# A change to a kernel

A Trainium2 kernel in raw Bass. Each change is traced through the code before it is run; then its result is given, and at the end why.

## The inputs

The reference program's inputs, by name, type and shape:

~~~text
L0_attn_x: float32 [8, 512, 128]
L0_attn_wavelengths: float32 [128]
L0_attn_phase_bias: float32 [128]
L0_attn_Wq: float32 [128, 128]
L0_attn_bq: float32 [128]
L0_attn_Wk: float32 [128, 128]
L0_attn_bk: float32 [128]
L0_attn_Wv: float32 [128, 128]
L0_attn_bv: float32 [128]
L0_attn_Wo: float32 [128, 128]
L0_attn_bo: float32 [128]
L0_ffn_gate_w: float32 [8, 128]
L0_ffn_expert_w: float32 [8, 128, 128]
L1_attn_W_in: float32 [128, 512]
L1_attn_K_conv: float32 [4, 1, 256]
L1_attn_b_conv: float32 [256]
L1_attn_W_x: float32 [128, 96]
L1_attn_W_dt: float32 [64, 256]
L1_attn_b_dt: float32 [256]
L1_attn_A_log: float32 [256, 16]
L1_attn_D: float32 [256]
L1_attn_W_out: float32 [256, 128]
L1_attn_b_out: float32 [128]
L1_ffn_sim_matrix: float32 [128, 16]
L1_ffn_gates: float32 [16]
L1_ffn_q_proj: float32 [16, 128, 64]
L1_ffn_k_proj: float32 [16, 128, 64]
L1_ffn_v_proj: float32 [16, 128, 64]
L1_ffn_o_proj: float32 [16, 64, 128]
~~~

## The kernel

This version passes the check below. Parts that the changes do not touch are left out, as marked.

~~~python
from contextlib import ExitStack
import math
import numpy as np
import concourse.bass as bass
from concourse import mybir
F32 = mybir.dt.float32
BF16 = mybir.dt.bfloat16
ALU = mybir.AluOpType
ACT = mybir.ActivationFunctionType
AX = mybir.AxisListType.X
P = 128
NB = 8
L = 512
NT = L // P
E1 = 8
E2 = 16
HD = 64
NS = 16
DI = 256
NH = DI // P
DR = 64
W3 = 96
EPS = 1e-5
TINY = 1e-24
LOW = -3.0e38
ROUND = 1.5 * 2.0 ** 23
TURN = float(np.nextafter(np.float32(2 * math.pi), np.float32(0)))
HEAD = 64
LEAD = 3
RING = 4
def seen(count):
    return count + HEAD
PAIRS = E2 // 2
UNIT = E2 + PAIRS
AHEAD = 2
def experts_at(r, b):
    base = 2 * NB * E1 + r * NB * UNIT
    return base + (b * UNIT - PAIRS if b else 0)
def pairs_at(r, b):
    return experts_at(r, b + 1) + (E2 if b < NB - 1 else 0)
def clock_of(i):
    return i if i < E2 else i + PAIRS if i < UNIT * NB - PAIRS else i + UNIT
def unit_at(u):
    b, e = divmod(u, UNIT)
    if e < E2:
        return u - (PAIRS if b else 0) if 0 <= b < NB else None
    return (u - PAIRS if b < NB else u - UNIT) if 1 <= b <= NB else None
CLOCK = range(-UNIT, UNIT * (NB + 1) + 16)
SLOTS = 8
GSLOTS = 16
LOOK = 5
def expert_before(r, m):
    r, m = divmod(r * NB * E2 + m - SLOTS, NB * E2)
    return experts_at(r, m // E2) + m % E2 + 1
def due(gens, u):
    for steps, start, at in gens:
        if u - start in at:
            next(steps)
def by_clock(front, first, front_at, back, back_at):
    return [(back(b), UNIT * b, back_at) for b in range(NB)] + [(front(b), UNIT * (b - 1), front_at) for b in range(first, NB)]
GROUP = 4
GT = GROUP * NT
FFN = NB * E1
HALF = GROUP * E1
FFN_CLOCK = range(-HALF, FFN + 4)
def ffn_clock(front, first, front_at, *more):
    return [(front(G), HALF * (G - 1), front_at) for G in range(first, NB // GROUP)] + list(more)
def norm_at(g):
    return g - NB * (1 if g < 2 * NB else 2 if g < 4 * NB else 3)
def ln_at(g):
    return g - NB * (1 if g < 2 * NB else 2)
UNITS = NH * NS
ALL = NB * UNITS
ON_POOL = (2, 5, 8, 11, 14)
HRING = 8
DRING = 6
# ... lines 77 to 79 left out
FRONT_IN = {"xT": 7, "dlt": 7, "conv0": 2, "conv1": 2, "z0": 2, "z1": 7, "res0": 2, "res1": 7, "out": 7}
FIRST_IN = {7: 1, 2: 4}
SCAN_CLOCK = range(-UNITS - 16, ALL + 12)
def on_pool(k):
    return k % UNITS // NH in ON_POOL
def products(k, pool):
    return sum(on_pool(i) == pool for i in range(k))
def states_on_dve(s):
    return s - states_on_pool(s)
def states_on_pool(s):
    return sum(i % NS in ON_POOL for i in range(s))
def sum_at(k):
    return max(k + (6 if on_pool(k) else 3), k // UNITS * UNITS + 7)
SUM_ORDER = sorted(range(ALL), key=lambda k: (sum_at(k), k))
SUM_RANK = {k: i + 1 for i, k in enumerate(SUM_ORDER)}
TURNS = sorted([(UNITS * (b - 1) + at, name, b) for b in range(NB) for name, at in (SECOND7 if b == 1 else FRONT7).items()]
# ... lines 96 to 101 left out
def sums_of(b, h):
    return max(SUM_RANK[b * UNITS + NH * s + h] for s in range(NS))
def on_clock(front, front_at, second_at, back=None, back_at=()):
    return ([(back(b), UNITS * (b + 1), back_at) for b in range(NB)] if back else []) + [
        (front(b), UNITS * (b - 1), second_at if b == 1 else front_at) for b in range(1, NB)]
def step(steps, slot, at):
    if slot in at:
        next(steps, None)
def finish(steps):
    for _ in steps:
        pass
def overlapped(front, main):
    finish(front(0, 0))
    for b in range(NB):
        main(b, b % 2, front(b + 1, 1 - b % 2) if b + 1 < NB else iter(()))
class Chain:
    def __init__(self, eng, sem):
        self.eng, self.sem, self.done = eng, sem, 0
    def link(self, instruction):
        instruction.then_inc(self.sem, 1)
        self.done += 1
        self.eng.wait_ge(self.sem, self.done)
def macaron(nc, x, wl, phase, WqT, bq, WkT, bk, Wv, bv, WoT, bo, gateT, expT, W_in, K_conv, b_conv, W_x,
            W_dt, b_dt, A_log, D, W_out, b_out, sim, gates, wqkv, wo2, out):
    with ExitStack() as ctx:
        def sb(name, shape, dt=F32):
            return ctx.enter_context(nc.sbuf_tensor(name, shape, dt))
        progress = []
        def sem(name):
            s = ctx.enter_context(nc.semaphore(name))
            progress.append(s)
            return s
        def plain(name):
            return ctx.enter_context(nc.semaphore(name))
        xs = sb("xs", [P, NB * L])
        ident = sb("ident", [P, P])
        identb = sb("identb", [P, P], BF16)
        ones = sb("ones", [P, P])
        half_neg = sb("half_neg", [P, E2])
        causal = sb("causal", [P, P], BF16)
        pick32 = sb("pick32", [W3, 32])
        pick = sb("pick", [W3, 32, P], BF16)
        pick2 = sb("pick2", [W3, E2 // 2, 2, HD], BF16)
        rev = sb("rev", [P, NT, E2])
        wq_sb, wk_sb, wv_sb, wo_sb = (sb(n, [P, P]) for n in ("wq_sb", "wk_sb", "wv_sb", "wo_sb"))
        wvo = sb("wvo", [P, P])
        brow = sb("brow", [P, P])
        bo_row = sb("bo_row", [P, P])
        bv_wide = sb("bv_wide", [P, P])
        cols = sb("cols", [P, 8])
        turn = sb("turn", [P, 4])
        gate_sb = sb("gate_sb", [P, E1])
        exp_sb = sb("exp_sb", [P, E1, P])
        sim_sb = sb("sim_sb", [P, E2])
        simn = sb("simn", [P, E2])
        simq = sb("simq", [P, E2])
        sig = sb("sig", [P, E2])
        wqkv_sb = sb("wqkv_sb", [P, E2, 3 * HD])
        wo2_sb = sb("wo2_sb", [P, E2 // 2, P])
        win_sb = sb("win_sb", [P, 2 * DI])
        wx_sb = sb("wx_sb", [P, DR + 2 * NS])
        wdt_sb = sb("wdt_sb", [DR + 1, DI])
        wout_sb = sb("wout_sb", [P, NH, P])
        kc = sb("kc", [P, NH, 4])
        wcv = sb("wcv", [P, 4, DI])
        bias_rows = sb("bias_rows", [3, P + DI])
        bias3 = sb("bias3", [3, P + DI], BF16)
        bout3 = sb("bout3", [3, L], BF16)
        ones3 = sb("ones3", [3, L], BF16)
        Dmat = sb("Dmat", [P, NH, P])
        D_sb = sb("D_sb", [P, NH])
        A = sb("A", [P, NH, NS])
        stats = sb("stats", [P, NT * 6])
        mv = sb("mv", [P, NT, 2])
        ve = sb("ve", [P, NT])
        rstd = sb("rstd", [P, NT])
        nsq = sb("nsq", [P, NT])
        invn = sb("invn", [P, NT])
        xn = sb("xn", [P, NT, P])
        xnT = [sb(f"xnT{i}", [P, L]) for i in range(2)]
        lg, eq, pos, oh1, oh2, wts, rem = (sb(n, [P, NT, E2]) for n in ("lg", "eq", "pos", "oh1", "oh2", "wts", "rem"))
        m1, m2, p1, den, anyon = (sb(n, [P, NT]) for n in ("m1", "m2", "p1", "den", "anyon"))
        ex = sb("ex", [P, NT, E2])
        w3 = sb("w3", [P, NT, W3], BF16)
        wT3 = [sb(f"wT3{i}", [W3, L], BF16) for i in range(3)]
        rev8 = sb("rev8", [P, GT, E1])
        gstats = sb("gstats", [P, GT * 6])
        gmv = sb("gmv", [P, GT, 2])
        gve, grstd, gnmr, gm1, gm2, gp1, gden, gex = (sb(n, [P, GT]) for n in ("gve", "grstd", "gnmr", "gm1", "gm2", "gp1", "gden", "gex"))
        glg, geq, gpos, goh1, goh2, gwts, grem = (sb(n, [P, GT, E1]) for n in ("glg", "geq", "gpos", "goh1", "goh2", "gwts", "grem"))
        grows = sb("grows", [P, P])
        xe = [sb(f"xe{i}", [P, L]) for i in range(RING)]
        both = sb("both", [P, 16, L])
        trn = [both[:, i, :] for i in range(2)]
        whole = [both[:, 2 + i, :] for i in range(2)]
        frac = both[:, 4:8, :]
        feat = both[:, 8:12, :]
        PT = both[:, 12:16, :]
        gxT = [both[:, b, :] for b in range(NB)]
        vext = sb("vext", [P, NT, P + 2])
        rden = sb("rden", [P, NT])
        qk_sb = sb("qk_sb", [P, NT, P])
        v2 = sb("v2", [P, NT, 2, HD])
        qT = sb("qT", [HD, L])
        kT = sb("kT", [HD, L])
        smax = sb("smax", [P, NT])
        nmax = sb("nmax", [P, NT])
        dens = sb("dens", [P, NT])
        prob = [sb(f"prob{i}", [P, L]) for i in range(2)]
        prT = [sb(f"prT{i}", [P, L]) for i in range(2)]
        at2 = sb("at2", [P, L])
        xpad = sb("xpad", [P, L + 4])
        rstd_s, nmr_s = (sb(n, [P, NB, NT]) for n in ("rstd_s", "nmr_s"))
        th = sb("th", [P, L])
        thr = sb("thr", [P, L])
        u2 = [sb(f"u2{i}", [P, NH, L]) for i in range(2)]
        g2 = [sb(f"g2{i}", [P, NH, L]) for i in range(2)]
        dlt = sb("dlt", [DR + 1, L])
        az = sb("az", [P, L])
        ez = sb("ez", [P, L])
        lz = sb("lz", [P, L])
        dt_ = [sb(f"dt{i}", [P, NH, L]) for i in range(2)]
        du = [sb(f"du{i}", [P, NH, L]) for i in range(2)]
        less = sb("less", [64, 32], BF16)
        Bs = prob + prT
        dB = [both[:, i, :] for i in range(DRING)]
        hc = [both[:, DRING + i, :] for i in range(HRING)]
        yg = both[:, DRING + HRING:16, :]
        wide = [t[:, h, :] for t in dt_ + du for h in range(NH)]
        w_rows = nc.dram_tensor("w_rows", [2 * NB, E2, L], F32).ap()
        rows_sb = [t[0:E2, :] for t in (th, thr)]
        gwide = [t[:, h, :] for t in dt_ + du + g2 + u2 for h in range(NH)]
        g_dram = nc.dram_tensor("g_dram", [2 * NB, E1, L], F32).ap()
        bc_dram = nc.dram_tensor("bc_dram", [NB, 2 * NS, L], F32).ap()
        bc_rows = xnT[0][0:2 * NS, :]
        hs = [sb(f"hs{i}", [P, L]) for i in range(HRING - RING)] + xe
        bcT3 = wT3
        xn_early = [t[:].rearrange("p (j c) -> p j c", j=NT) for t in hs[0:GROUP]]
        gxT_late = [t[:] for t in (prob[1], prT[0], prT[1], at2)] + gxT[GROUP:]
        Cs = [at2[:], qk_sb[:].rearrange("p j c -> p (j c)")]
        xn_odd = prob[0][:].rearrange("p (j c) -> p j c", j=NT)
        bias_rest, bias_part, bias_own = (t[0:3, 0:P + DI] for t in (az, ez, lz))
        taps = both[:, 8:10, :]
        tap_rows = [hs[0], hs[1]]
        bank = [ctx.enter_context(nc.psum_tensor(f"bank{i}", [P, L], F32)) for i in range(8)]
        decay = [bank[0], bank[6]]
        def front_bank(name, b):
            return bank[FRONT_IN[name] if b or name == "out" else FIRST_IN[FRONT_IN[name]]]
        C_bank = [bank[3], bank[1]]
        x_in = [plain(f"x_in{i}") for i in range(2)]
        w_ffn = plain("w_ffn")
        w_in = plain("w_in")
        set_pool, set_dve, set_pe, set_act = (plain(n) for n in ("set_pool", "set_dve", "set_pe", "set_act"))
        chain_dve = plain("chain_dve")
        chain_pool = plain("chain_pool")
        layer_done = plain("layer_done")
        stored = plain("stored")
        rows_out = plain("rows_out")
        g_out = plain("g_out")
        gwide_in = [plain(f"gwide_in{i}") for i in range(GSLOTS)]
        gT_ps, gT_sb = sem("gT_ps"), sem("gT_sb")
        bc_out = plain("bc_out")
        B_in = [plain(f"B_in{i}") for i in range(RING)]
        C_in = [plain(f"C_in{i}") for i in range(2)]
        rows_ps, rows_made = sem("rows_ps"), sem("rows_made")
        wide_in = [plain(f"wide_in{i}") for i in range(SLOTS)]
        gvar_made, grstd_made, gnmr_made, gex_in, gex_out, gw3_made = (
            sem(n) for n in ("gvar_made", "grstd_made", "gnmr_made", "gex_in", "gex_out", "gw3_made"))
        ln_var = sem("ln_var")
        ln_rstd = sem("ln_rstd")
        sc_var, sc_rstd = sem("sc_var"), sem("sc_rstd")
        xn_made = sem("xn_made")
        xT_ps = sem("xT_ps")
        xT_sb = sem("xT_sb")
        gxn_made, gxT_ps, gxT_sb = sem("gxn_made"), sem("gxT_ps"), sem("gxT_sb")
        nsq_made = sem("nsq_made")
        invn_made = sem("invn_made")
        lg_ps = sem("lg_ps")
        w3_made = sem("w3_made")
        wT_ps = sem("wT_ps")
        wT_sb = sem("wT_sb")
        bc_ps = sem("bc_ps")
        xe_made = sem("xe_made")
        xe_used = sem("xe_used")
        acc_ps = sem("acc_ps")
        acc_used = sem("acc_used")
        ex_in = sem("ex_in")
        ex_out = sem("ex_out")
        qk_ps, turn_used, frac_made, feat_made, v_ps, v_made, s_ps, p_made = (
            sem(n) for n in ("qk_ps", "turn_used", "frac_made", "feat_made", "v_ps", "v_made", "s_ps", "p_made"))
        qkv_sb, qkT_ps, qkT_sb, sc_ps, nmax_made, prob_made, pT_ps, pT_sb, at_ps, at_sb = (
            sem(n) for n in ("qkv_sb", "qkT_ps", "qkT_sb", "sc_ps", "nmax_made", "prob_made", "pT_ps", "pT_sb", "at_ps", "at_sb"))
        nmr_made, bank7_ps, part_ps, dlt_sb, g_made, th_made, thr_made, u_made, Du_done, ez_made, ln_made, dt_made, gates_made, \
            bcT_sb, C_ps, dA_made, dB_made, h_made, hc_dve, hc_pool, hc_used, yg_made = (
                sem(n) for n in ("nmr_made", "bank7_ps", "part_ps", "dlt_sb", "g_made", "th_made", "thr_made", "u_made", "Du_done", "ez_made",
                                 "ln_made", "dt_made", "gates_made", "bcT_sb", "C_ps",
                                 "dA_made", "dB_made", "h_made", "hc_dve", "hc_pool", "hc_used", "yg_made"))
        loads = [
            (wq_sb[:], WqT), (wk_sb[:], WkT), (wv_sb[:], Wv), (wo_sb[:], WoT),
            (cols[:, 0:1], wl.unsqueeze(1)), (cols[:, 1:2], phase.unsqueeze(1)), (cols[:, 2:3], bq.unsqueeze(1)),
            (cols[:, 3:4], bk.unsqueeze(1)), (cols[:, 4:5], bv.unsqueeze(1)),
            (bo_row[:], bo.unsqueeze(0).to_broadcast([P, P])),
            (bias_rows[:, 0:P], b_out.unsqueeze(0).to_broadcast([3, P])),
            (bias_rows[:, P:P + DI], b_conv.unsqueeze(0).to_broadcast([3, DI])),
            (sig[:], gates.unsqueeze(0).to_broadcast([P, E2])),
# ... lines 307 to 313 left out
        LOADED = 16 * len(loads)
        xr = x.rearrange("b (j p) c -> b p j c", p=P)
        outr = out.rearrange("b (j p) c -> b p j c", p=P)
        def tile(b, j):
            return xs[:, bass.ds(b * L + j * P, P)]
        def seq(b):
            return xs[:, bass.ds(b * L, L)]
        def layer_end(eng, layer):
            eng.drain().then_inc(layer_done, 1)
            eng.wait_ge(layer_done, 4 * (layer + 1))
# ... lines 324 to 326 left out
            def load_x(b):
                sp.dma_start(xs[:, b * L:(b + 1) * L].rearrange("p (j c) -> p j c", j=NT), xr[b]).then_inc(x_in[b // GROUP], 16)
            for b in range(GROUP):
                load_x(b)
            for dst, src in ffn_loads:
                sp.dma_start(dst, src).then_inc(w_ffn, 16)
            for s in progress:
                sp.sem_inc(s, HEAD)
            for b in range(GROUP, NB):
                load_x(b)
            with nc.allow_non_contiguous_dma(reason="small vectors, one element to a partition"):
                for dst, src in loads:
                    sp.dma_start(dst, src).then_inc(w_in, 16)
            def store(b):
                sp.wait_ge(acc_used, seen(5 * NB + b + 1))
                sp.dma_start(outr[b], xs[:, b * L:(b + 1) * L].rearrange("p (j c) -> p j c", j=NT)).then_inc(stored, 16)
            def rows_to_dram(r, b):
                sp.wait_ge(rows_made, seen(r * NB + b + 1))
                sp.dma_start(w_rows[r * NB + b], rows_sb[b % 2]).then_inc(rows_out, 16)
            def widen(r, m):
                n = r * NB * E2 + m
                c, e = divmod(m, E2)
                if e == 0:
                    sp.wait_ge(rows_out, 16 * (r * NB + c + 1))
                if n >= SLOTS:
                    sp.wait_ge(xe_made, seen(expert_before(r, m)))
                else:
                    sp.wait_ge(xe_made, seen(2 * FFN - GSLOTS + n + 1))
                sp.dma_start(wide[n % SLOTS], w_rows[r * NB + c, e:e + 1, :].to_broadcast([P, L])).then_inc(wide_in[n % SLOTS], 16)
            def bc_to_dram(b):
                sp.wait_ge(dlt_sb, seen(2 * (b + 1)))
                sp.dma_start(bc_dram[b], bc_rows).then_inc(bc_out, 16)
            def widen_B(s):
                b, e = divmod(s, NS)
                if e == 0:
                    sp.wait_ge(bc_out, 16 * (b + 1))
                if s == 0:
                    sp.wait_ge(at_ps, seen(NT * NB))
                if s >= RING:
                    sp.wait_ge(dB_made, seen(NH * (s + 1 - RING)))
                sp.dma_start(Bs[s % RING][:], bc_dram[b, e:e + 1, :].to_broadcast([P, L])).then_inc(B_in[s % RING], 16)
            def widen_C(s):
                b, e = divmod(s, NS)
                n = states_on_pool(s)
                if n >= 2:
                    sp.wait_ge(hc_pool, seen(NH * (n - 1)))
                else:
                    sp.wait_ge(xe_made, seen(2 * FFN + NB * UNIT))
                sp.dma_start(Cs[n % 2], bc_dram[b, NS + e:NS + e + 1, :].to_broadcast([P, L])).then_inc(C_in[n % 2], 16)
            def scan():
                bc_to_dram(0)
                for U in SCAN_CLOCK:
                    if U == 5:
                        bc_to_dram(1)
                    if (U + 4) % UNITS == 0 and 2 <= (U + 4) // UNITS + 1 < NB:
                        bc_to_dram((U + 4) // UNITS + 1)
                    if U % 2 and 0 <= (U + 9) // 2 < NB * NS:
                        widen_B((U + 9) // 2)
                    if U % 2 == 0 and 0 <= (U + 6) // 2 < NB * NS and (U + 6) // 2 % NS in ON_POOL:
                        widen_C((U + 6) // 2)
            def ffn(r):
                for n in range(r * FFN, (r + 1) * FFN):
                    b, e = divmod(n, E1)
                    if b % GROUP == 0 and e == 0:
                        sp.wait_ge(gT_sb, seen(b // GROUP + 1))
                        for q in range(GROUP):
                            sp.dma_start(g_dram[b + q].rearrange("e (j t) -> j e t", j=NT), grows[q * NT * E1:(q + 1) * NT * E1, :]).then_inc(g_out, 16)
                    if e == 0:
                        sp.wait_ge(g_out, 16 * (b // GROUP + 1) * GROUP)
                    if n >= GSLOTS:
                        sp.wait_ge(xe_made, seen(n + 1 - GSLOTS))
                    sp.dma_start(gwide[n % GSLOTS], g_dram[b, e:e + 1, :].to_broadcast([P, L])).then_inc(gwide_in[n % GSLOTS], 16)
            ffn(0)
            ffn(1)
            for r in range(2):
                if r:
                    scan()
                sent = 0
                for u in CLOCK:
                    if (u - 18) % UNIT == 0 and 0 <= (u - 18) // UNIT + 1 < NB:
                        rows_to_dram(r, (u - 18) // UNIT + 1)
                    while sent < NB * E2 and sent // E2 * UNIT + sent % E2 <= u + LOOK:
                        widen(r, sent)
                        sent += 1
                    if r and (u - 4) % UNIT == 0 and 0 <= (u - 4) // UNIT - 2 < NB - 1:
                        store((u - 4) // UNIT - 2)
            store(NB - 1)
            sp.wait_ge(stored, 16 * NB)
        @block.gpsimd
        def _(pool):
            chain = Chain(pool, chain_pool)
            chain.link(pool.memset(ident[:], 0.0))
            pool.affine_select(out=ident[:], in_=ident[:], compare_op=ALU.not_equal, fill=1.0, base=0,
                               pattern=[[-1, P]], channel_multiplier=1).then_inc(set_pool, 1)
            chain.link(pool.memset(half_neg[:], -0.5))
            chain.link(pool.memset(pick32[:], 0.0))
            for part in range(3):
                chain.link(pool.affine_select(out=pick32[:], in_=pick32[:], compare_op=ALU.not_equal, fill=1.0,
                                              base=-32 * part, pattern=[[-1, 32]], channel_multiplier=1))
            chain.link(pool.iota(rev8[:], pattern=[[0, GT], [-1, E1]], base=E2, channel_multiplier=0,
                                 allow_small_or_imprecise_dtypes=True))
            pool.memset(w3[:], 0.0).then_inc(set_pool, 1)
            def rest_of_constants():
                chain.link(pool.memset(ones[:], 1.0))
                chain.link(pool.memset(causal[:], 0.0))
                chain.link(pool.affine_select(out=causal[:], in_=causal[:], compare_op=ALU.is_ge, fill=LOW, base=0,
                                              pattern=[[-1, P]], channel_multiplier=1))
                chain.link(pool.iota(rev[:], pattern=[[0, NT], [-1, E2]], base=E2, channel_multiplier=0,
                                     allow_small_or_imprecise_dtypes=True))
                for m in (xpad[:, 0:1], xpad[:, L + 1:L + 4]):
                    chain.link(pool.memset(m, 0.0))
                chain.link(pool.memset(ones3[:], 1.0))
                chain.link(pool.memset(dlt[DR:DR + 1, :], 1.0))
                pool.memset(vext[:, :, P:P + 2], 1.0).then_inc(set_pool, 1)
                pool.wait_ge(w_in, LOADED)
                pool.tensor_copy(taps.rearrange("p a c -> p (a c)").rearrange("p (k c) -> p k c", c=P),
                                 kc[:].rearrange("p h k -> p (h k)").unsqueeze(2).to_broadcast([P, NH * 4, P])).then_inc(set_pool, 1)
                pool.wait_ge(set_dve, 4)
                pool.tensor_tensor(simn[:], simq[:], half_neg[:], ALU.pow).then_inc(set_pool, 1)
                pool.wait_ge(set_act, 5)
                scan_weights()
            def group_rstd(r, G):
                pool.wait_ge(gvar_made, seen(r * 2 + G + 1))
                pool.tensor_tensor(grstd[:], gve[:], half_neg[:, 0:GT], ALU.pow).then_inc(grstd_made, 1)
            def rstd_of(g):
                pool.wait_ge(ln_var, seen(norm_at(g) + 1))
                pool.tensor_tensor(rstd[:], ve[:], half_neg[:, 0:NT], ALU.pow).then_inc(ln_rstd, 1)
            def invn_of(n):
                pool.wait_ge(nsq_made, seen(n + 1))
                pool.tensor_tensor(invn[:], nsq[:], half_neg[:, 0:NT], ALU.pow).then_inc(invn_made, 1)
            def scan_rstd(b):
                pool.wait_ge(sc_var, seen(b + 1))
                pool.tensor_tensor(rstd_s[:, b, :], ve[:], half_neg[:, 0:NT], ALU.pow).then_inc(sc_rstd, 1)
            def norms(layer):
                for b in range(1 if layer == 3 else 0, NB):
                    if layer == 1 and b == NB - 2:
                        group_rstd(1, 0)
                    rstd_of(layer * NB + b)
                    if layer in (3, 5):
                        invn_of((layer // 4) * NB + b)
                    if layer == 3 and b >= LEAD:
                        scan_rstd(b - LEAD)
                if layer == 3:
                    for b in range(NB - LEAD, NB):
                        if b == NB - 1:
                            finish(scan(4, early=True))
                        scan_rstd(b)
            def scan(layer, early=False):
                def front(b):
                    for h in range(NH):
                        pool.wait_ge(dt_made, seen(NH * b + h + 1))
                        pool.wait_ge(u_made, seen(NH * b + h + 1))
                        pool.tensor_tensor(du[b % 2][:, h, :], dt_[b % 2][:, h, :], u2[b % 2][:, h, :], ALU.mult).then_inc(gates_made, 1)
                        yield
                if early:
                    return front(0)
                def dB_of(k):
                    b, s, h = k // UNITS, k // NH, k % NH
                    if k % UNITS < NH:
                        pool.wait_ge(gates_made, seen(NH * b + h + 1))
                    pool.wait_ge(B_in[s % RING], 16 * (s // RING + 1))
                    if k >= DRING:
                        pool.wait_ge(h_made, seen(k + 1 - DRING))
                    pool.tensor_tensor(dB[k % DRING], du[b % 2][:, h, :], Bs[s % RING][:], ALU.mult).then_inc(dB_made, 1)
                def times_C(k):
                    n = states_on_pool(k // NH)
                    pool.wait_ge(C_in[n % 2], 16 * (n // 2 + 1))
                    pool.wait_ge(h_made, seen(k + 1))
                    if k >= HRING:
                        pool.wait_ge(hc_used, seen(SUM_RANK[k - HRING]))
                    pool.tensor_tensor(hc[k % HRING], hs[k % HRING][:], Cs[n % 2], ALU.mult).then_inc(hc_pool, 1)
                steps = on_clock(front, (15, 18), (17, 19))
                for U in SCAN_CLOCK:
                    if 0 <= U + 3 < ALL:
                        dB_of(U + 3)
                    for k in (U - 4, U - 3):
                        if 0 <= k < ALL and on_pool(k) and U == k + 3 + k % NH:
                            times_C(k)
                    due(steps, U)
            def scan_weights():
                for k in range(4):
                    pool.tensor_tensor(wcv[:, k, :], win_sb[:, 0:DI], tap_rows[k // 2][:, (k % 2) * DI:(k % 2 + 1) * DI], ALU.mult)
                pool.tensor_tensor(Dmat[:], ident[:].unsqueeze(1).to_broadcast([P, NH, P]), D_sb[:].unsqueeze(2).to_broadcast([P, NH, P]), ALU.mult)
                link = chain.link
                link(pool.tensor_copy(bias3[:], bias_rows[:]))
                link(pool.tensor_tensor(bias_rest, bias_rows[:], bias3[:], ALU.subtract))
                link(pool.tensor_tensor(bias_own, bias3[:], ident[0:3, 0:1].to_broadcast([3, P + DI]), ALU.mult))
                for part in (1, 2):
                    link(pool.tensor_copy(bias3[:], bias_rest))
                    link(pool.tensor_tensor(bias_rest, bias_rest, bias3[:], ALU.subtract))
                    link(pool.tensor_tensor(bias_part, bias3[:], ident[0:3, part:part + 1].to_broadcast([3, P + DI]), ALU.mult))
                    link(pool.tensor_tensor(bias_own, bias_own, bias_part, ALU.add))
                link(pool.tensor_copy(bias3[:], bias_own))
                link(pool.tensor_copy(bout3[:].rearrange("p (j c) -> p j c", j=NT), bias3[:, 0:P].unsqueeze(1).to_broadcast([3, NT, P])))
            for layer in range(6):
                if layer in (0, 2):
                    for G in range(1 if layer == 2 else 0, NB // GROUP):
                        group_rstd(layer // 2, G)
                    if layer == 0:
                        rest_of_constants()
                    else:
                        rstd_of(3 * NB)
                        invn_of(0)
                elif layer == 4:
                    scan(layer)
                else:
                    norms(layer)
                layer_end(pool, layer)
        @block.scalar
        def _(act):
            act.preload_act_table_set("exp_and_others")
            def xT_copy(g, par, reader=None, count=None, ps=0):
                act.wait_ge(xT_ps, seen(ln_at(g) + 1))
                if reader is not None:
                    act.wait_ge(reader, seen(count))
                act.activation(xnT[par][:], bank[ps][:], ACT.Copy).then_inc(xT_sb, 1)
            def ffn(layer, r, early=False):
                def front(G):
                    def normed(s):
                        act.wait_ge(gnmr_made, seen(2 * r + G + 1))
                        if not early:
                            act.wait_ge(gxT_ps, seen(r * NB + GROUP * G + s - 1))
                        to = xn_early[s] if early else xn_odd if s % 2 else xn
                        for j in range(NT):
                            k = NT * s + j
                            act.activation(to[:, j, :], tile(GROUP * G + s, j), ACT.Identity,
                                           bias=gnmr[:, k:k + 1], scale=grstd[:, k:k + 1]).then_inc(gxn_made, 1)
                    def turned(s):
                        b = GROUP * G + s
                        act.wait_ge(gxT_ps, seen(r * NB + b + 1))
                        act.activation((gxT_late if layer == 2 else gxT)[b], bank[0][:], ACT.Copy).then_inc(gxT_sb, 1)
                    ahead = GROUP if early else 2
                    for s in range(GROUP + ahead):
                        if s >= ahead:
                            turned(s - ahead)
                        if s < GROUP:
                            normed(s)
                        yield
                    act.wait_ge(gex_in, seen(2 * r + G + 1))
                    act.activation(gex[:], gm2[:], ACT.Exp).then_inc(gex_out, 1)
                    yield
                    act.wait_ge(gT_ps, seen(2 * r + G + 1))
                    act.wait_ge(g_out, 16 * GROUP * (2 * r + G))
                    act.activation(grows[:], bank[4 if early else 1][:, 0:P], ACT.Copy).then_inc(gT_sb, 1)
                    yield
                if early:
                    return front(0)
                def prep():
                    act.wait_ge(w_in, LOADED)
                    act.activation(sig[:], sig[:], ACT.Exp, scale=-1.0).then_inc(set_act, 1)
                    act.activation(A[:], A[:], ACT.Exp).then_inc(set_act, 1)
                    act.wait_ge(set_pe, 1)
                    act.activation(wvo[:], bank[0][:, 0:P], ACT.Copy).then_inc(set_act, 1)
                    yield
                    act.wait_ge(set_pe, 4)
                    for k in range(2):
                        act.activation(tap_rows[k][:], bank[4 + k][:], ACT.Copy).then_inc(set_act, 1)
                    yield
                steps = ffn_clock(front, 1 if layer == 2 else 0, (6, 7, 8, 9, 10, 11, 17, 21), (prep(), HALF, (4, 10)) if layer == 0 else (routed(3, 0, early=True), HALF, (7, 17, 21, 25)))
                for u in FFN_CLOCK:
                    due(steps, u)
            def attention(layer):
                def front(b, par):
                    xT_copy(layer * NB + b, par, v_ps, b - 1)
                    yield
                    act.wait_ge(s_ps, seen(NT * b))
                    for k in range(4):
                        act.wait_ge(frac_made, seen(4 * b + k + 1))
                        act.activation(feat[:, k, :], frac[:, k, :], ACT.Sin, scale=TURN).then_inc(feat_made, 1)
                    yield
                group = ffn(2, 1, early=True)
                def main(b, par, ahead):
                    act.wait_ge(acc_ps, seen(b))
                    for k in range(NT):
                        act.wait_ge(s_ps, seen(NT * b + k + 1))
                        act.activation(PT[:, k, :], bank[2 + k % 2][:], ACT.Exp, scale=1.0 / math.sqrt(P)).then_inc(p_made, 1)
                        step(ahead, k, (0,))
                        if 2 <= NT * (b - NB + 3) + k < 2 + 2 * GROUP:
                            next(group)
                    finish(ahead)
                overlapped(front, main)
                finish(group)
            def routed(layer, r, early=False):
                def front(b):
                    n = r * NB + b
                    act.wait_ge(xe_made, seen(experts_at(r, b - 2) + E2 if b > 1 else 0))
                    xT_copy(layer * NB + b, b % 2, ps=1)
                    yield
                    act.wait_ge(ex_in, seen(n + 1))
                    act.activation(ex[:], lg[:], ACT.Exp).then_inc(ex_out, 1)
                    yield
                    act.wait_ge(rows_ps, seen(n + 1))
                    if n > 1:
                        act.wait_ge(rows_out, 16 * (n - 1))
                    act.activation(rows_sb[b % 2], bank[1][0:E2, :], ACT.Copy).then_inc(rows_made, 1)
                    yield
                    act.wait_ge(wT_ps, seen(n + 1))
                    act.wait_ge(bc_ps, seen(PAIRS * max(0, n - 2)))
                    act.activation(wT3[b % 3][:], bank[1][0:W3, 0:L // 2].bitcast(BF16), ACT.Copy).then_inc(wT_sb, 1)
                    yield
                if early:
                    return front(0)
                def back(b):
                    n = r * NB + b
                    act.wait_ge(qkT_ps, seen(n + 1))
                    act.activation(qT[:], bank[0][0:HD, :], ACT.Copy).then_inc(qkT_sb, 1)
                    act.activation(kT[:], bank[0][HD:P, :], ACT.Copy).then_inc(qkT_sb, 1)
                    yield
                    for t in range(NT):
                        w = (t + 1) * P
                        act.wait_ge(nmax_made, seen(NT * n + t + 1))
                        act.wait_ge(pT_ps, seen(NT * n + t - 1))
                        act.activation(prob[t % 2][:, 0:w], bank[6][:, 0:w], ACT.Exp, bias=nmax[:, t:t + 1],
                                       scale=HD ** -0.5, accum_out=dens[:, t:t + 1]).then_inc(prob_made, 1)
                        yield
                        act.wait_ge(pT_ps, seen(NT * n + t + 1))
                        act.wait_ge(at_ps, seen(NT * n + t - 1))
                        act.activation(prT[t % 2][:, 0:w], bank[0][:, 0:w], ACT.Copy).then_inc(pT_sb, 1)
                        yield
                    act.wait_ge(at_ps, seen(NT * (n + 1)))
                    act.activation(at2[:], bank[7][:], ACT.Copy).then_inc(at_sb, 1)
                    yield
                def qkv_copies(b):
                    act.wait_ge(xe_used, seen(experts_at(r, b) + E2))
                    for h in range(2):
                        qkv = bank[4 + h][:, 0:2 * 3 * HD].rearrange("p (j c) -> p j c", j=2)
                        act.activation(qk_sb[:, 2 * h:2 * h + 2, :], qkv[:, :, 0:P], ACT.Copy).then_inc(qkv_sb, 1)
                        for d in range(2):
                            act.activation(v2[:, 2 * h:2 * h + 2, d, :], qkv[:, :, P:3 * HD], ACT.Copy).then_inc(qkv_sb, 1)
                steps = by_clock(front, 1 if layer == 3 else 0, (6, 14, 17, 19), back, (18, 22, 23, 25, 26, 28, 29, 31, 32, 34))
                if layer == 3:
                    steps.append((scan(4, early=True), UNIT * (NB - 1), (10, 14, 20, 21, 24, 27, 30, 33, 34, 35, 36, 38, 41)))
                for u in CLOCK:
                    if u % UNIT == E2 and 0 <= u < UNIT * NB:
                        qkv_copies(u // UNIT)
                    due(steps, u)
            def scan(layer, early=False):
                def front(b):
                    g, par = layer * NB + b, b % 2
                    act.wait_ge(nmr_made, seen(b + 1))
                    act.wait_ge(xT_ps, seen(ln_at(g)))
                    for j in range(NT):
                        act.activation(xn[:, j, :], tile(b, j), ACT.Identity, bias=nmr_s[:, b, j:j + 1], scale=rstd_s[:, b, j:j + 1]).then_inc(xn_made, 1)
                    yield
                    act.wait_ge(xT_ps, seen(ln_at(g) + 1))
                    act.activation(xpad[:, 1:L + 1], front_bank("xT", b)[:], ACT.Copy).then_inc(xT_sb, 1)
                    yield
                    def tanh_u(h):
                        act.wait_ge(bank7_ps, seen(IN7[f"conv{h}", b]))
                        act.wait_ge(u_made, seen(NH * b + h))
                        act.activation(th[:], front_bank(f"conv{h}", b)[:], ACT.Tanh, scale=0.5).then_inc(th_made, 1)
                    if b == 0:
                        act.preload_act_table_set("exp_and_others")
                        act.wait_ge(xe_made, seen(experts_at(0, NB - 2) + E2))
                        act.wait_ge(bc_ps, seen(PAIRS * (NB - 1)))
                        act.wait_ge(rows_out, 16 * NB)
                    act.wait_ge(bank7_ps, seen(IN7["dlt", b]))
                    if b >= 3:
                        act.wait_ge(C_ps, seen(states_on_dve(NS * (b - 2))))
                    act.activation(bcT3[b % 3][0:32, :], front_bank("dlt", b)[DR:W3, :], ACT.Copy).then_inc(bcT_sb, 1)
                    act.activation(dlt[0:DR, :], front_bank("dlt", b)[0:DR, :], ACT.Copy).then_inc(dlt_sb, 1)
                    if b:
                        act.wait_ge(bc_out, 16 * b)
                    act.activation(bc_rows, front_bank("dlt", b)[DR:W3, :], ACT.Copy).then_inc(dlt_sb, 1)
                    yield
                    tanh_u(0)
                    yield
                    for part in (1, 2):
                        act.wait_ge(part_ps, seen(2 * b + part))
                        act.activation(bcT3[b % 3][32 * part:32 * (part + 1), :], front_bank("dlt", b)[0:32, :], ACT.Copy).then_inc(bcT_sb, 1)
                        yield
                    tanh_u(1)
                    yield
                    act.preload_act_table_set("natural_log_exp_and_others")
                    for h in range(NH):
                        n = 2 * (NH * b + h)
                        act.wait_ge(bank7_ps, seen(IN7[f"z{h}", b]))
                        act.activation(az[:], front_bank(f"z{h}", b)[:], ACT.Abs).then_inc(ez_made, 1)
                        act.wait_ge(ez_made, seen(n + 1))
                        act.activation(ez[:], az[:], ACT.Exp, scale=-1.0).then_inc(ez_made, 1)
                        yield
                        act.wait_ge(ez_made, seen(n + 2))
                        act.wait_ge(dt_made, seen(NH * b + h))
                        act.activation(lz[:], ez[:], ACT.Ln, bias=1.0).then_inc(ln_made, 1)
                        yield
                    act.preload_act_table_set("exp_and_others")
                    for h in range(NH):
                        act.wait_ge(bank7_ps, seen(IN7[f"res{h}", b]))
                        act.wait_ge(g_made, seen(NH * b + h))
                        act.activation(thr[:], front_bank(f"res{h}", b)[:], ACT.Tanh, scale=0.5).then_inc(thr_made, 1)
                        yield
                if early:
                    return front(0)
                def decay_of(k):
                    b, s, h = k // UNITS, k // NH % NS, k % NH
                    if s == 0:
                        act.wait_ge(dt_made, seen(NH * b + h + 1))
                    if k >= len(decay):
                        act.wait_ge(h_made, seen(k + 1 - len(decay)))
                    act.activation(decay[k % len(decay)][:], dt_[b % 2][:, h, :], ACT.Exp, scale=A[:, h, s:s + 1]).then_inc(dA_made, 1)
                steps = on_clock(front, (-13, -10, -6, -5, -2, 1, 4, 11, 12, 13, 14, 16, 19), (-4, -1, 3, 4, 5, 7, 10, 13, 14, 15, 16, 17, 20))
                for U in SCAN_CLOCK:
                    if 0 <= U + 1 < ALL:
                        decay_of(U + 1)
                    due(steps, U)
            for layer, work in enumerate((lambda: ffn(0, 0), lambda: attention(1), lambda: ffn(2, 1),
                                          lambda: routed(3, 0), lambda: scan(4), lambda: routed(5, 1))):
# ... lines 734 to 736 left out
        def _(pe):
            def xT(g, ps=0):
                pe.wait_ge(xT_sb, seen(ln_at(g)))
                for j in range(NT):
                    pe.wait_ge(xn_made, seen(NT * ln_at(g) + j + 1))
                    m = pe.transpose(bank[ps][:, j * P:(j + 1) * P], xn[:, j, :], ident[:])
                m.then_inc(xT_ps, 1)
            def logits(g, n, par, w, e):
                pe.wait_ge(xT_sb, seen(ln_at(g) + 1))
                pe.wait_ge(wT_sb, seen(n))
                for j in range(NT):
                    m = pe.matmul(bank[1][:, j * e:(j + 1) * e], xnT[par][:, j * P:(j + 1) * P], w[:, 0:e], start=True, stop=True)
                m.then_inc(lg_ps, 1)
# ... lines 750 to 760 left out
                    def scored(s):
                        b = GROUP * G + s
                        pe.wait_ge(gxT_sb, seen(r * NB + b + 1))
                        for j in range(NT):
                            k = NT * s + j
                            m = pe.matmul(bank[4 if early else 1][:, k * E1:(k + 1) * E1], (gxT_late if layer == 2 else gxT)[b][:, j * P:(j + 1) * P], gate_sb[:], start=True, stop=True)
                        m.then_inc(lg_ps, 1)
# ... lines 768 to 872 left out
            def routed(layer, r, early=False):
# ... lines 874 to 898 left out
                def back(b):
                    n = r * NB + b
                    g = layer * NB + b
                    def scores(t):
                        pe.wait_ge(prob_made, seen(NT * n + t))
                        s = bank[6]
                        q = qT[:, t * P:(t + 1) * P]
                        pe.matmul(s[:, t * P:(t + 1) * P], q, kT[:, t * P:(t + 1) * P], start=True, stop=False)
                        m = pe.matmul(s[:, t * P:(t + 1) * P], identb[:], causal[:], start=False, stop=True)
                        if t:
                            m = pe.matmul(s[:, 0:t * P], q, kT[:, 0:t * P], start=True, stop=True)
                        m.then_inc(sc_ps, 1)
                    def turned(t):
                        pe.wait_ge(prob_made, seen(NT * n + t + 1))
                        pe.wait_ge(pT_sb, seen(NT * n + t))
                        for k in range(t + 1):
                            m = pe.transpose(bank[0][:, k * P:(k + 1) * P], prob[t % 2][:, k * P:(k + 1) * P], ident[:])
                        m.then_inc(pT_ps, 1)
                    def attended(t):
                        if t == 0:
                            pe.wait_ge(acc_used, seen(g))
                        pe.wait_ge(pT_sb, seen(NT * n + t + 1))
                        for k in range(t + 1):
                            m = pe.matmul(bank[7][:, t * P:(t + 1) * P], v2[:, k, :, :].rearrange("p a c -> p (a c)"),
                                          prT[t % 2][:, k * P:(k + 1) * P], start=(k == 0), stop=(k == t))
                        m.then_inc(at_ps, 1)
                    pe.wait_ge(qkv_sb, seen(6 * (n + 1)))
                    pe.wait_ge(pT_sb, seen(NT * n))
                    for j in range(NT):
                        m = pe.transpose(bank[0][:, j * P:(j + 1) * P], qk_sb[:, j, :], ident[:])
                    m.then_inc(qkT_ps, 1)
                    yield
                    pe.wait_ge(qkT_sb, seen(2 * (n + 1)))
                    scores(0)
                    yield
                    turned(0)
                    scores(1)
                    yield
                    turned(1)
                    scores(2)
                    yield
                    attended(0)
                    yield
                    turned(2)
                    scores(3)
                    yield
                    attended(1)
                    yield
                    attended(2)
                    yield
                    turned(3)
                    yield
                    attended(3)
                    yield
                def unit(i, b, e):
# ... lines 954 to 956 left out
                    for j in range(NT):
                        x_e = xe[i % RING][:, j * P:(j + 1) * P]
                        if e < E2:
                            m = pe.matmul(bank[4 + j // 2][:, (j % 2) * 3 * HD:(j % 2 + 1) * 3 * HD], x_e, wqkv_sb[:, e, :],
                                          start=(e == 0 and j % 2 == 0), stop=(e == E2 - 1 and j % 2 == 1))
                        else:
# ... lines 963 to 965 left out
                def spread(c, k):
                    p = c * PAIRS + k
                    if p > 1:
                        q, m = divmod(p - 2, PAIRS)
                        pe.wait_ge(xe_made, seen(pairs_at(r, q) + m + 1))
                    pe.matmul(bank[2 + p % 2][:], pick2[:, k, :, :].rearrange("p a c -> p (a c)"), wT3[c % 3][:], start=True, stop=True).then_inc(bc_ps, 1)
# ... lines 972 to 1044 left out
                def back(b):
                    into_bank7("out", b)
                    pe.matmul(front_bank("out", b)[:], ones3[:, 0:P], bout3[:], start=True, stop=False)
                    for h in range(NH):
                        pe.wait_ge(yg_made, seen(NH * b + h + 1))
                        for j in range(NT):
                            m = pe.matmul(front_bank("out", b)[:, j * P:(j + 1) * P], yg[:, h, j * P:(j + 1) * P], wout_sb[:, h, :],
                                          start=False, stop=(h == NH - 1 and j == NT - 1))
                    m.then_inc(acc_ps, 1)
                    yield
                if early:
                    return front(0)
                def spread_C(s):
                    d = states_on_dve(s)
                    if s % NS == 0:
                        pe.wait_ge(bcT_sb, seen(3 * (s // NS + 1)))
                    if d >= 2:
                        pe.wait_ge(hc_dve, seen(NH * (d - 1)))
                    pe.matmul(C_bank[d % 2][:], pick[:, NS + s % NS, :], bcT3[s // NS % 3][:], start=True, stop=True).then_inc(C_ps, 1)
                def skip_u(b, h):
                    pe.wait_ge(u_made, seen(NH * b + h + 1))
                    if b:
                        pe.wait_ge(yg_made, seen(NH * (b - 1) + h + 1))
                    pe.matmul(bank[4 + h][:], Dmat[:, h, :], u2[b % 2][:, h, :], start=True, stop=False).then_inc(Du_done, 1)
                def sum_of(k):
                    pool = on_pool(k)
                    pe.wait_ge(hc_pool if pool else hc_dve, seen(products(k + 1, pool)))
                    pe.matmul(bank[4 + k % NH][:], ident[:], hc[k % HRING], start=False, stop=(SUM_RANK[k] == sums_of(k // UNITS, k % NH))).then_inc(hc_used, 1)
# ... lines 1073 to 1088 left out
        def _(dve):
            chain = Chain(dve, chain_dve)
            link = chain.link
            def over(v, e):
                return v.unsqueeze(2).to_broadcast([P, NT, e])
            def over16(v):
                return v.unsqueeze(2).to_broadcast([P, GT, E1])
# ... lines 1096 to 1098 left out
            link(dve.tensor_copy(pick[:], pick32[:].unsqueeze(2).to_broadcast([W3, 32, P])))
            dve.tensor_copy(pick2[:].rearrange("k e a c -> k (e a) c"), pick32[:, 0:E2].unsqueeze(2).to_broadcast([W3, E2, HD])).then_inc(set_dve, 1)
            def moments(b, split, done):
                for j in range(NT):
# ... lines 1103 to 1122 left out
            def argmax(v, top, onehot, e):
                link(dve.tensor_reduce(top, v, AX, ALU.max))
                link(dve.tensor_tensor(eq[:, :, 0:e], v, over(top, e), ALU.is_equal))
                link(dve.tensor_tensor(pos[:, :, 0:e], eq[:, :, 0:e], rev[:, :, 0:e], ALU.mult))
                link(dve.tensor_reduce(p1[:], pos[:, :, 0:e], AX, ALU.max))
                link(dve.tensor_tensor(onehot, rev[:, :, 0:e], over(p1[:], e), ALU.is_equal))
            def top_two(e):
                argmax(lg[:, :, 0:e], m1[:], oh1[:, :, 0:e], e)
                link(dve.scalar_tensor_tensor(rem[:, :, 0:e], oh1[:, :, 0:e], LOW, lg[:, :, 0:e], ALU.mult, ALU.add))
                yield
                argmax(rem[:, :, 0:e], m2[:], oh2[:, :, 0:e], e)
            def three_parts(v, r, parts, e, done):
                link(dve.tensor_copy(parts[:, :, 0:e], v))
                link(dve.tensor_tensor(r, v, parts[:, :, 0:e], ALU.subtract))
                link(dve.tensor_copy(parts[:, :, 32:32 + e], r))
                link(dve.tensor_tensor(r, r, parts[:, :, 32:32 + e], ALU.subtract))
                dve.tensor_copy(parts[:, :, 64:64 + e], r).then_inc(done, 1)
# ... lines 1140 to 1219 left out
                def residual(b):
                    dve.wait_ge(xe_used, seen(base + E1 * (b + 1)))
                    dve.scalar_tensor_tensor(seq(b), bank[7 - b % 2][:], 0.5, seq(b), ALU.mult, ALU.add).then_inc(acc_used, 1)
# ... lines 1223 to 1275 left out
            def routed(layer, r, early=False):
# ... lines 1277 to 1313 left out
                def back(b):
                    n = r * NB + b
                    for t in range(NT):
                        dve.wait_ge(sc_ps, seen(NT * n + t + 1))
                        link(dve.tensor_reduce(smax[:, t:t + 1], bank[6][:, 0:(t + 1) * P], AX, ALU.max))
                        dve.tensor_scalar(nmax[:, t:t + 1], smax[:, t:t + 1], -HD ** -0.5, None, ALU.mult).then_inc(nmax_made, 1)
                        yield
                    dve.wait_ge(at_sb, seen(n + 1))
                    link(dve.tensor_scalar(rden[:], dens[:], 2.0, None, ALU.mult))
                    link(dve.reciprocal(rden[:], rden[:]))
                    yield
                    dve.wait_ge(xe_used, seen(pairs_at(r, b) + PAIRS))
                    for j in range(NT):
                        m = dve.scalar_tensor_tensor(tile(b, j), bank[7][:, j * P:(j + 1) * P], rden[:, j:j + 1], tile(b, j), ALU.mult, ALU.add)
                    m.then_inc(acc_used, 1)
                    yield
                    if layer == 3:
                        dve.wait_ge(acc_used, seen(layer * NB + b + 1))
                        yield from moments(b, True, sc_var)
                        yield
                        dve.wait_ge(sc_rstd, seen(b + 1))
                        dve.scalar_tensor_tensor(nmr_s[:, b, :], mv[:, :, 0], -1.0, rstd_s[:, b, :], ALU.mult, ALU.mult).then_inc(nmr_made, 1)
                        yield
# ... lines 1337 to 1361 left out
                    def u_of(h):
                        dve.wait_ge(th_made, seen(NH * b + h + 1))
                        if b >= 2:
                            dve.wait_ge(Du_done, seen(NH * (b - 2) + h + 1))
                        dve.scalar_tensor_tensor(u2[par][:, h, :], th[:], 1.0, front_bank(f"conv{h}", b)[:], ALU.add, ALU.mult).then_inc(u_made, 1)
# ... lines 1367 to 1378 left out
                def back(b):
                    par = b % 2
                    for h in range(NH):
                        dve.wait_ge(hc_used, seen(sums_of(b, h)))
                        if b:
                            dve.wait_ge(acc_ps, seen(NB + b))
                        dve.scalar_tensor_tensor(yg[:, h, :], bank[4 + h][:], 0.25, g2[par][:, h, :], ALU.mult, ALU.mult).then_inc(yg_made, 1)
                        yield
                    dve.wait_ge(acc_ps, seen(NB + b + 1))
                    dve.tensor_tensor(seq(b), seq(b), front_bank("out", b)[:], ALU.add).then_inc(acc_used, 1)
                    yield
                if early:
                    return front(0)
                def times_C(k):
                    dve.wait_ge(h_made, seen(k + 1))
                    d = states_on_dve(k // NH)
                    dve.wait_ge(C_ps, seen(d + 1))
                    if k >= HRING:
                        dve.wait_ge(hc_used, seen(SUM_RANK[k - HRING]))
                    dve.tensor_tensor(hc[k % HRING], hs[k % HRING][:], C_bank[d % 2][:], ALU.mult).then_inc(hc_dve, 1)
                def scan_of(k):
                    dve.wait_ge(dA_made, seen(k + 1))
                    dve.wait_ge(dB_made, seen(k + 1))
                    if k >= HRING:
                        pool = on_pool(k - HRING)
                        dve.wait_ge(hc_pool if pool else hc_dve, seen(products(k - HRING + 1, pool)))
                    dve.tensor_tensor_scan(hs[k % HRING][:], decay[k % len(decay)][:], dB[k % DRING], 0.0, ALU.mult, ALU.add).then_inc(h_made, 1)
# ... lines 1406 to 1416 left out
def kernel(**inputs):
# ... lines 1418 to 1436 left out
    for name, v in laid.items():
        v = _np.ascontiguousarray(v)
        arrays[f"in_{name}_dram"] = v
        args.append(nc.dram_tensor(f"in_{name}_dram", v.shape, _mybir.dt.from_np(v.dtype), kind="ExternalInput").ap())
    args.append(nc.dram_tensor("out_0_dram", (8, 512, 128), _mybir.dt.float32, kind="ExternalOutput").ap())
# ... lines 1442 to 1445 left out
~~~

## The check

Each version is built for the chip and then run in the instruction-level simulator with its race detector on. The run must end, and the outputs must be finite and agree with the reference within bounds. A version can fail by a data race, a semaphore race, a deadlock, NaN or inf, wrong values, a read of memory that it has not written, or a refusal by the build. The simulator fills memory that was never written with NaN and refuses most reads of bytes that still belong to an earlier tile.

## Change 1, to the kernel above

~~~diff
--- before.py
+++ after.py
@@ -202,8 +202,8 @@
         rden = sb("rden", [P, NT])
         qk_sb = sb("qk_sb", [P, NT, P])
         v2 = sb("v2", [P, NT, 2, HD])
-        qT = sb("qT", [HD, L])
-        kT = sb("kT", [HD, L])
+        qT = sb("qT", [P, L])
+        kT = sb("kT", [P, L])
         smax = sb("smax", [P, NT])
         nmax = sb("nmax", [P, NT])
         dens = sb("dens", [P, NT])
@@ -427,6 +427,8 @@
                                  allow_small_or_imprecise_dtypes=True))
             pool.memset(w3[:], 0.0).then_inc(set_pool, 1)
             def rest_of_constants():
+                chain.link(pool.memset(qT[:], 0.0))
+                chain.link(pool.memset(kT[:], 0.0))
                 chain.link(pool.memset(ones[:], 1.0))
                 chain.link(pool.memset(causal[:], 0.0))
                 chain.link(pool.affine_select(out=causal[:], in_=causal[:], compare_op=ALU.is_ge, fill=LOW, base=0,
@@ -629,8 +631,8 @@
                 def back(b):
                     n = r * NB + b
                     act.wait_ge(qkT_ps, seen(n + 1))
-                    act.activation(qT[:], bank[0][0:HD, :], ACT.Copy).then_inc(qkT_sb, 1)
-                    act.activation(kT[:], bank[0][HD:P, :], ACT.Copy).then_inc(qkT_sb, 1)
+                    act.activation(qT[0:HD, :], bank[0][0:HD, :], ACT.Copy).then_inc(qkT_sb, 1)
+                    act.activation(kT[0:HD, :], bank[0][HD:P, :], ACT.Copy).then_inc(qkT_sb, 1)
                     yield
                     for t in range(NT):
                         w = (t + 1) * P
~~~

### Trace

1. The diff, hunk by hunk.
 - Hunk 1: `qT` and `kT` grow from `[HD, L]` to `[P, L]` in SBUF.
 - Hunk 2: Pool gets two memsets of the full `qT` and `kT` at the head of `rest_of_constants`, through `chain.link` (semaphore `chain_pool`).
 - Hunk 3: ScalarE in `back(b)` of `routed` writes `qT[0:HD, :]` and `kT[0:HD, :]` instead of `[:]`; sources `bank[0][0:HD, :]` and `bank[0][HD:P, :]` and increments of `qkT_sb` stay.

2. Space. A `[64, 512]` fp32 tensor reserves 2048 bytes per partition on all partitions, so `[128, 512]` reserves the same 2048. Growth is zero.

3. Shapes of the ScalarE copies. `qT[0:HD, :]` is `[64, 512]`, source `[64, 512]`. The `kT` copy reads PSUM partitions 64..127 and writes SBUF partitions 0..63, as before. Both legal.

4. The readers of `qT` and `kT`. In `scores(t)`: `q = qT[:, t * P:(t + 1) * P]` is now `[128, 128]`, and `kT[:, t * P:(t + 1) * P]` is `[128, 128]`. The contraction dimension goes from 64 to 128 on both operands, so they match. Output `s[:, t*P:(t+1)*P]` stays `[128, 128]` in `bank[6]`. For t=3, `kT[:, 0:384]` gives N=384, within one bank. Rows 64..127 add 0*0 = 0 if the memsets hold and nothing else writes those rows.

5. Does anything write rows 64..127 afterwards? The printed writers are the two `act.activation` lines with `[0:HD, :]`, and the memsets. Names aliasing other tensors: `Bs = prob + prT`, `Cs = [at2, qk_sb]`, `wide` on `dt_ + du`, `gwide` adds `g2 + u2`, `rows_sb` on `th, thr`, `bc_rows` on `xnT[0]`, `hs` with `xe`, `gxT_late` on `prob[1], prT, at2`. None touches `qT` or `kT`. Omitted `attention` and `routed` lines cannot be inspected; an old view `[HD, L]` used with `[:]` there would be the concern, but every printed use is accounted for.

6. Is the upper half of a zero weight safe with causal masking? `identb` times `causal` follows with `start=False` on the same columns of the bank; the first matmul writes 128 output partitions as before, since M is the 128 columns of `q`. The has_written bits are therefore set on the same quadrants and columns. For t>0 the third matmul uses `start=True` and only clears bits, after the diagonal block has finished. Unchanged.

7. Memset order against the PE readers. Pool issues the memset inside `rest_of_constants`, called in layer 0 after both `group_rstd` calls. `chain.link` increments `chain_pool` and Pool waits for it. Then `layer_end(pool, 0)` runs `eng.drain().then_inc(layer_done, 1)`, and each engine that runs it waits `layer_done >= 4 * (layer + 1)`. The first `back(0)` is in layer 3, beyond three such ends. PE and ScalarE endings are in omitted lines, yet the count 4 requires four engines to pass through. Memset to PE read is thus ordered, and memset to the ScalarE overwrite too.

8. Does the chain count still agree? `Chain.link` increments `self.done` and waits on that same value; two more links shift later waits by two on one engine only. `chain_pool` is used only by Pool in the printed text. `set_pool` counts are not touched: the memsets do not increment it, so `dve`/`pe` waits on `set_pool` still mean the same events. `w3[:]` with `set_pool` stands before them. The unlinked `w3` memset is still in flight perhaps, but touches other bytes.

9. Does the delay create a cycle? `rest_of_constants` depends on nothing new; the memsets wait only on themselves. Pool reaches `set_pool` for `vext` a little later, and other engines wait longer.

10. Could the `group_rstd` in layer 0 or a neighbour share bytes with the memset? `grstd`, `gve`, `half_neg` are separate tensors. The race detector finds no shared range.

11. Reuse between batches. `qT` for b+1 is overwritten after `qkT_ps >= n+1`. PE issues the transposes of b+1 after `wait_ge(pT_sb, seen(NT * n))`, by which time `turned(3)` has completed behind `scores(3)`, since matmuls complete in program order. The wider read of rows 64..127 meets no later writer. Both r=0 and r=1 keep zeros.

12. Operand rules: PE operands start at partition 0 with 128 rows, fp32 on both sides; the identity matmul already uses 128 rows. Tile position with K=128 is the full array. Memset of fp32 on Pool in SBUF is legal.

13. Weighing. The riskiest new access is the PE read of `qT` and `kT` rows 64..127. It is closed by `chain.link(pool.memset(qT[:], 0.0))` and its twin, followed by `layer_end(pool, layer)`, and by ScalarE writing only `[0:HD, :]`. The sum gains only exact zeros. The version is expected to pass; what remains is the unseen lines.

Verdict before the run: it passes the check (chance of passing: 95 in 100).

### Result

The version passed the check. It also gave the right result on a Trainium2 chip.

## Why change 1 passed

A near version failed with a data race:

~~~text
RaceCondition: Serialization hazard (Pool instruction with Q7 core 4 writing SBUF partitions 64-79 then Pool instruction with Q7 core 0 writing SBUF partitions 64-79): the earlier instruction is Pool instruction #16 and engine Pool is only synchronized with Pool instructions through #15 when the current instruction issues; two Q7 cores both reading, or both writing, the same 16 SBUF partitions at the same time can corrupt data and hang the Pool engine (seen on trn2 hardware). Make the Pool engine wait for the earlier instruction's completion before it issues the current one.
Earlier instruction:
[cut]
~~~

From that version to this one:

~~~diff
--- before.py
+++ after.py
@@ -428,6 +428,6 @@
             pool.memset(w3[:], 0.0).then_inc(set_pool, 1)
             def rest_of_constants():
-                chain.link(pool.memset(qT[HD:P, :], 0.0))
-                chain.link(pool.memset(kT[HD:P, :], 0.0))
+                chain.link(pool.memset(qT[:], 0.0))
+                chain.link(pool.memset(kT[:], 0.0))
                 chain.link(pool.memset(ones[:], 1.0))
                 chain.link(pool.memset(causal[:], 0.0))
~~~

The deciding rule comes from the message: two Q7 cores must not both read, or both write, the same 16 SBUF partitions at the same time, so a wait or an explicit drain on Pool must first cover the earlier instruction. Cores are counted from the operand's start partition.

`Chain.link` waits after its own instruction, so nothing orders the first link of `rest_of_constants` behind its predecessor. That predecessor is the second `group_rstd`, whose `pow` on `grstd[:]` starts at partition 0 and only increments `grstd_made`. Pool never waits for that semaphore.

In the near version `pool.memset(qT[HD:P, :], 0.0)` starts at partition 64, so core 0 writes 64-79. In the earlier instruction core 4 owned those partitions. The message reports that pair of cores, with Pool synchronized only through #15; that #16 is the second `pow` is likely, as the text naming it is cut. The bytes differ, yet the partitions are shared.

Here `pool.memset(qT[:], 0.0)` starts at 0, so core 4 keeps 64-79 in both instructions and the overlap is harmless. The later `dlt[DR:DR + 1, :]` memset also starts at 64, but the link on `ones3` before it and its own link close both sides.

The values hold because ScalarE writes only `[0:HD, :]`, so rows 64 to 127 stay zero in both operands of `scores`. `layer_end` orders the memsets before the reads in layer 3.

The trace in hindsight. The forecast was right. Steps 4, 5 and 7 decided it: matching contraction of 128, no printed writer of the upper rows, and three layer ends before the first `back(0)`.

Step 6 is false in "only clears bits": for t>0 the third matmul also writes columns 0 to t*P, which is 384 columns at t=3. The conclusion stands, since the diagonal columns are disjoint.

Step 10 tested only shared bytes against `grstd`. It never tested which Q7 core serves which partitions, the risk that the near version met. Steps 5 and 7 leaned partly on left-out lines; the run raises no unseen writer or missing order there.

To carry over. A wait placed after the new instruction does not order that instruction behind the one before.
